# A change to a kernel

A Trainium2 kernel in raw Bass. Each change is traced through the code before it is run; then its result is given, and at the end why.

## The inputs

The reference program's inputs, by name, type and shape:

~~~text
x: float32 [4, 128, 128]
ctx_1024: float32 [4, 2048, 128]
mask_BxS2_if0: int32 [4, 2048]
mask_1x1xSxS2_ik0: int32 [1, 1, 128, 2048]
L0_xattn_Wk: float32 [128, 128]
L0_xattn_bk: float32 [128]
L0_xattn_Wv: float32 [128, 128]
L0_xattn_bv: float32 [128]
L0_xattn_Wq: float32 [128, 128]
L0_xattn_bq: float32 [128]
L0_xattn_Woff: float32 [80, 128]
L0_xattn_boff: float32 [80]
L0_xattn_Wo: float32 [128, 128]
L0_xattn_bo: float32 [128]
L0_attn_Wq: float32 [128, 128]
L0_attn_Wk: float32 [128, 128]
L0_attn_Wv: float32 [128, 128]
L0_attn_Wo: float32 [128, 128]
L0_attn_gn_weight: float32 [128]
L0_attn_gn_bias: float32 [128]
L0_ffn_Wg: float32 [8, 128]
L0_ffn_W1: float32 [8, 512, 128]
L0_ffn_b1: float32 [8, 512]
L0_ffn_Wo: float32 [128, 256]
L0_ffn_bo: float32 [128]
L1_xattn_Wq: float32 [128, 128]
L1_xattn_bq: float32 [128]
L1_xattn_Wk: float32 [128, 128]
L1_xattn_bk: float32 [128]
L1_xattn_Wv: float32 [128, 128]
L1_xattn_bv: float32 [128]
L1_xattn_Wo: float32 [128, 128]
L1_xattn_bo: float32 [128]
L1_attn_attention_mask: bool [2, 256]
L1_attn_ln1_w: float32 [128]
L1_attn_ln1_b: float32 [128]
L1_attn_ln2_w: float32 [128]
L1_attn_ln2_b: float32 [128]
L1_attn_conv_w: float32 [128, 2]
L1_attn_Wq: float32 [128, 64]
L1_attn_Wk: float32 [128, 64]
L1_attn_Wv: float32 [128, 128]
L1_attn_Wg: float32 [128, 128]
L1_attn_Wout: float32 [128, 128]
L1_attn_router_w: float32 [16, 8, 2]
L1_attn_w1: float32 [128, 352]
L1_attn_w3: float32 [128, 352]
L1_attn_w2: float32 [352, 128]
L1_ffn_router_w: float32 [8, 128]
L1_ffn_w1: float32 [8, 128, 512]
L1_ffn_w2: float32 [8, 512, 128]
~~~

## The kernel

This version passes the check below. Parts that the changes do not touch are left out, as marked.

~~~python
from contextlib import ExitStack
import concourse.bass as bass
import numpy as np
from concourse import mybir
F32 = mybir.dt.float32
BF16 = mybir.dt.bfloat16
I32 = mybir.dt.int32
ALU = mybir.AluOpType
ACT = mybir.ActivationFunctionType
AX = mybir.AxisListType
RMAX = bass.bass_isa.ReduceOp.max
P = 128
B = 4
D = 128
S2 = 2048
H = 16
HD = D // H
# ... lines 18 to 20 left out
NE = 8
HID0 = 256
HID1 = 512
FF = 352
FFT = [(0, 128), (128, 128), (256, 96)]
# ... lines 26 to 31 stand in the diff
BACK_AT = (10, 13, 16, 19)
WARM = 13
LN_A, LN_B, LN_C, LN_D, LN_E, LN_E2, LN_F = range(7)
PAIR = (0, 1, 3, 6)
def bf16_bits(a):
    return (np.ascontiguousarray(a).view(np.uint32) >> 16).astype(np.uint16)
def constants():
# ... lines 39 to 54 left out
    inv = 1.0 / 10000.0 ** (np.arange(0, HD, 2, dtype=np.float32) / np.float32(HD))
    fr = np.arange(P, dtype=np.float32)[:, None] * inv[None, :].astype(np.float32)
    emb = np.concatenate([fr, fr], 1).astype(np.float32)
    cos, sin = np.cos(emb), np.sin(emb) * np.where(np.arange(HD) < HD // 2, -1, 1)
    cosT, sinT = np.tile(cos.T, (H, 1)), np.tile(sin.T, (H, 1))
    sc = 1.0 / np.sqrt(HD)
# ... lines 61 to 66 left out
    c["c_head16"] = (np.arange(P)[:, None] // HD == np.arange(H)[None, :]).astype(np.float32)
    c["c_head"] = (np.arange(P)[:, None] // HD % 4 == np.arange(4)[None, :]).astype(np.float32)
    g = np.kron(np.eye(H), np.full((HD, HD), 1.0 / HD))
# ... lines 70 to 134 left out
def program(nc, t, out):
    ctx = ExitStack()
    with ctx:
        def sb(name, shape, dt=F32):
            return ctx.enter_context(nc.sbuf_tensor(name, shape, dt))
        def sem(name):
            return ctx.enter_context(nc.semaphore(name))
# ... lines 142 to 149 left out
        head16 = sb("head16_sb", [P, H])
        X = sb("X", [P, B, D])
# ... lines 152 to 159 left out
        ident = sb("ident", [P, P])
# ... lines 161 to 163 left out
        head = sb("head_sb", [P, 4])
# ... lines 165 to 183 left out
        SCR = sb("SCR", [P, 5120])
# ... lines 185 to 202 left out
        KEEP = sb("KEEP", [P, 5120])
# ... lines 204 to 213 left out
        GPOS = ga([P, 1])
# ... lines 215 to 226 left out
        PT = later([P, 2, H, P])
        keep = room(KEEP, 5120)
        after = room(KEEP, 5120)
# ... lines 230 to 239 left out
        PRD = sb("PRD", [P, NK, 4, HD])
        SCO = sb("SCO", [P, B, H, NK])
        GSK = SK.rearrange("p b k q -> p b (k q)")
        VS = keep([P, B, H, NK * HD]).rearrange("p b h (k d) -> p b h k d", k=NK)
# ... lines 244 to 246 left out
        CTT = sb("CTT", [P, TOK])
# ... lines 248 to 250 left out
        T0 = after([P, B, P])
        T1 = after([P, B, P])
        qT = after([P, B, P])
        kT = after([P, B, P])
        vq = after([P, B, P])
        OM = after([P, 4, P])
        QB = room(SCR, 5120)([P, 2, H, P])
        PR = sb("PR", [P, B, NE])
        EX = sb("EX", [P, B, NE])
        CMP = after_sel([P, B, NE, NE])
        CMQ = after_sel([P, B, NE, NE])
        RK = sb("RK", [P, B, NE])
        S1 = sb("S1", [P, B])
        CW = sb("CW", [P, B, NE])
# ... lines 265 to 277 stand in the diff
        RSTDX = sb("RSTDX", [P, B])
        MIX = sb("MIX", [P, 4])
        QK = after_a([P, B, 2, 64])
        QR = after_a([P, B, 2, 64])
# ... lines 282 to 294 left out
        BK = ctx.enter_context(nc.psum_tensor("BK", [P, 8, 512], F32))
        bank = lambda i: BK[:, i, :]
        loads = {n: sem("in_" + n) for n in (
            "x", "ident", "rows", "crows", "cols", "w_a", "win", "tail", "pos", "sel", "w_b", "w_c",
            "w_c1", "w_d", "w_e", "w_f1", "w_f2", "decay", "flags")}
        dve_chain = sem("dve_chain")
        act_chain = sem("act_chain")
        pool_chain = sem("pool_chain")
        ln_var, ln_rstd, ln_xhat = sem("ln_var"), sem("ln_rstd"), sem("ln_xhat")
        ln_xT_ps, ln_xT = sem("ln_xT_ps"), sem("ln_xT")
        consts_ready = sem("consts_ready")
        kvw_ps, kvw_ready = sem("kvw_ps"), sem("kvw_ready")
        kd_ps, kd_ready, vd_ready = sem("kd_ps"), sem("kd_ready"), sem("vd_ready")
        a_q_ps, a_qT, a_qq, a_off_ps, a_y, a_r = (sem("a_" + n) for n in ("q_ps", "qT", "qq", "off_ps", "y", "r"))
        a_sk_odd = sem("a_sk_odd")
        a_ix_ps, a_abs, a_w = sem("a_ix_ps"), sem("a_abs"), sem("a_w")
        a_samp_ps, a_sk_even, a_tr_ps, a_prod, a_vs = (sem("a_" + n) for n in ("samp_ps", "sk_even", "tr_ps", "prod", "vs"))
        a_z, a_exp, a_dev, a_sco, a_soft, a_ctx = (sem("a_" + n) for n in ("z", "exp", "dev", "sco", "soft", "ctx"))
        ctx_ready, ctxT_ps, ctxT_ready, proj_ps = (sem(n) for n in ("ctx_ready", "ctxT_ps", "ctxT_ready", "proj_ps"))
        xb_ready, x_ready = sem("xb_ready"), sem("x_ready")
        b_qk_ps, b_v_ps, b_rot, b_v = (sem("b_" + n) for n in ("qk_ps", "v_ps", "rot", "v"))
        b_blk, b_blk3, b_s_ps, b_pt, b_o_ps, b_oT, b_oc_ps = (sem("b_" + n) for n in ("blk", "blk3", "s_ps", "pt", "o_ps", "oT", "oc_ps"))
# ... lines 317 to 325 stand in the diff
            sem("l_" + n) for n in ("ld", "le", "oc", "sq", "vs", "std", "ff_ps", "ffs", "ff", "xa"))
        flag_rows, flag_all, flag_a, flag_d = (sem("flag_" + n) for n in ("rows", "all", "a", "d"))
        ga_chain = sem("ga_chain")
        ga_in, ga_sum_ps, ga_pos, ga_ix, ga_abs, ga_w, ga_kv_ps, ga_kv = (
            sem("ga_" + n) for n in ("in", "sum_ps", "pos", "ix", "abs", "w", "kv_ps", "kv"))
        ga_samp, ga_add, ga_zero, ga_tr, ga_prod, ga_out, ga_z, ga_exp, ga_ctx = (
            sem("ga_" + n) for n in ("samp", "add", "zero", "tr", "prod", "out", "z", "exp", "ctx"))
        gd_in, gd_mask, gd_m0, gd_kv_ps, gd_k, gd_v = (sem("gd_" + n) for n in ("in", "mask", "m0", "kv_ps", "k", "v"))
        gd_q, gd_s_ps, gd_chain, gd_neg, gd_exp, gd_tr, gd_p, gd_o_ps, gd_o, gd_oT_ps, gd_oT = (
            sem("gd_" + n) for n in ("q", "s_ps", "chain", "neg", "exp", "tr", "p", "o_ps", "o", "oT_ps", "oT"))
        stored = sem("stored")
# ... lines 337 to 366 left out
        def vcopy(act, u):
# ... lines 368 to 370 left out
            act.activation(VS[:, b, 4 * G:4 * G + 4, :, :], src[:, :, :, HD:2 * HD], ACT.Copy).then_inc(a_vs, 1)
        sbank = lambda e: bank((0, 1, 2, 7)[e % 4])
# ... lines 373 to 377 left out
        hbank = lambda u: bank(HBANKS[u % 6])
# ... lines 379 to 381 left out
        def _(sp):
            def load(dst, src, s):
                sp.dma_start(dst, src).then_inc(loads[s], 16)
# ... lines 385 to 418 left out
            with sp.If(flagged(sp, flag_d, FDI)):
                sp.wait_ge(d_om, B)
# ... lines 421 to 430 left out
        def _(pool):
            chain = [0]
            def settle(ins):
                chain[0] += 1
                ins.then_inc(pool_chain, 1)
                pool.wait_ge(pool_chain, chain[0])
            pool.memset(MHALF[:, :], -0.5).then_inc(consts_ready, 1)
            pool.memset(KVW[:, :, 2 * D:2 * D + 16], 0.0).then_inc(consts_ready, 1)
            pool.memset(ones[:, :], 1.0).then_inc(consts_ready, 1)
            pool.wait_ge(consts_ready, 3)
            def power(n):
                for h in range(2):
                    pool.wait_ge(ln_var, 2 * n + 1 + h)
                    pair = slice(2 * h, 2 * h + 2)
                    pool.tensor_tensor(RSTD[:, pair], VE[:, pair], MHALF[:, pair], ALU.pow).then_inc(ln_rstd, 1)
            def with_bias(n, name):
                stages_done(pool, n) if n else pool.wait_ge(loads["x"], 16)
                pool.wait_ge(loads["rows"], 16) if name == "bo" else pool.wait_ge(loads["crows"], 32)
                pool.tensor_tensor(XB[:, :, :], X[:, :, :], row(name).unsqueeze(1).to_broadcast([P, B, D]),
# ... lines 450 to 454 left out
            for s in STAGES:
                if s == "A":
                    for g in (1, 2):
                        pool.wait_ge(a_y, g)
                        settle(pool.tensor_scalar(YW2[:, :], Y[:, g, :], 0.0, -1.0, ALU.is_lt, ALU.mult))
                        settle(pool.tensor_scalar(IX2[:, :], Y[:, g, :], float(S2) / (S2 - 1), None, ALU.mult))
# ... lines 461 to 470 left out
                    by_query = mid.unsqueeze(1).to_broadcast([96, B, P])
                    for g, dst in ((1, YW2), (2, IX2)):
                        ins = pool.tensor_tensor(dst.rearrange("p (b q) -> p b q", b=B),
# ... lines 474 to 480 left out
                if s == "B":
# ... lines 482 to 484 left out
                    for b in range(B):
                        if b >= 2:
                            pool.wait_ge(b_s_ps, 4 * (b - 1))
                        pool.tensor_tensor(QB[:, b % 2, 12:16, :], qT[:, b, :].unsqueeze(1).to_broadcast([P, 4, P]),
                                           head16[:, 12:16].unsqueeze(2).to_broadcast([P, 4, P]), ALU.mult)\
                            .then_inc(b_blk3, 1)
# ... lines 491 to 510 stand in the diff
                    pool.tensor_tensor(RSTDX[:, :], VEX[:, :], MHALF[:, :], ALU.pow).then_inc(l_rstdx, 1)
                    pool.wait_ge(loads["crows"], 32)
                    pool.wait_ge(l_qkv, 3)
                    cs = crows[:, ROPE1].rearrange("p (a n) -> p a n", a=2)
                    qk = QK[:, :, :, :].rearrange("p b a n -> p (b a n)")
# ... lines 516 to 526 left out
        def _(act):
            chain = [0]
            def settle(ins):
                chain[0] += 1
                ins.then_inc(act_chain, 1)
                act.wait_ge(act_chain, chain[0])
            def load(dst, src, s):
                act.dma_start(dst, src).then_inc(loads[s], 16)
            load(ident[:, :], t["c_ident"], "ident")
            load(rows[:, 0:EARLY], t["rows"][:, 0:EARLY].to_broadcast([P, EARLY]), "rows")
            load(R[96:99, :, :], t["c_half"].bitcast(BF16), "sel")
            load(SEL[:, :, :], t["c_sel"].bitcast(BF16), "sel")
            def norm_T(n, bk):
                act.wait_ge(ln_xT_ps, xT_count(n))
                act.activation(XT[:, :], bank(bk), ACT.Copy).then_inc(ln_xT, 1)
            def ctx_T(s, bk):
                k = CTXT.index(s)
                act.wait_ge(ctxT_ps, k + 1)
                act.activation(CTT[:, :], bank(bk), ACT.Copy, scale=-0.5 if s == "A" else 1.0).then_inc(ctxT_ready, 1)
            def tail():
                act.wait_ge(kd_ps, 1)
                act.activation(kTd[:, :, :], bank(3), ACT.Identity, bias=col("x_bk")).then_inc(kd_ready, 1)
            for s in STAGES:
                if s == "A":
# ... lines 551 to 553 left out
                    act.activation(QpT[:, :], bank(6), ACT.Identity, bias=col("bq")).then_inc(a_qT, 1)
# ... lines 555 to 557 left out
                    load(crows[:, :], t["c_rows"].to_broadcast([P, 1088]), "crows")
                    def evac(G, i):
# ... lines 560 to 563 left out
                        dst, src = sampled(i, n)
                        act.activation(dst, src, ACT.Copy).then_inc(a_sk_odd, 1)
                    def exponentials(G):
                        act.wait_ge(a_z, G + 1)
                        z = SCO[:, :, 4 * G:4 * G + 4, :]
                        act.activation(z, z, ACT.Exp).then_inc(a_exp, 1)
# ... lines 570 to 598 left out
                    with act.If(flagged(act, flag_a, FAI)):
                        act.sem_inc(ga_abs, 1)
                        act.wait_ge(ga_pos, 1)
                        with act.Fori(0, B) as b:
                            with act.Fori(0, S2 // P) as c:
                                it = b * (S2 // P) + c
                                act.wait_ge(ga_kv, 1 + 2 * it + 2)
                                for e in range(E1):
# ... lines 607 to 609 left out
                                    act.activation(GW[:, e % 20 // NK, e % NK, :], BK[:, 0, 0:P], ACT.Abs,
                                                   bias=GPOS).then_inc(ga_abs, 1)
                        act.wait_ge(ga_z, 1)
                        act.activation(SCO[:, :, :, :], SCO[:, :, :, :], ACT.Exp).then_inc(ga_exp, 1)
                    ctx_T("A", 6)
                if s == "B":
                    norm_T(LN_B, 7)
                    act.wait_ge(b_v_ps, 1)
                    act.activation(vq[:, :, :], bank(4), ACT.Copy).then_inc(b_v, 1)
                    act.wait_ge(b_rot, 1)
                    act.wait_ge(loads["flags"], 80)
                    for b in range(B):
                        if b >= 2:
                            act.wait_ge(b_s_ps, 4 * (b - 1))
                        for h in range(12):
                            ins = act.activation(QB[:, b % 2, h, :], qT[:, b, :], ACT.Copy, scale=head16[:, h:h + 1])
# ... lines 626 to 628 left out
                    act.activation(T0[:, :, :], bank(4), ACT.Square).then_inc(b_sq, 1)
                    act.wait_ge(b_var_ps, 1)
                    act.activation(T1[:, :, :], bank(5), ACT.Sqrt, bias=col("eps")).then_inc(b_std, 1)
                if s in "CF":
# ... lines 633 to 635 left out
                    act.activation(EX[:, :, :], EX[:, :, :], ACT.Exp).then_inc(r_exp, 1)
                    for e in range(NE):
                        n = k * NE + e
                        if s == "C":
                            for p in (2 * e, 2 * e + 1):
# ... lines 641 to 644 left out
                                act.activation(SG[:, e % 2, p % 2, :], hbank(2 * p + 1), ACT.Sigmoid, bias=cols[:, o:o + 1])\
# ... lines 646 to 649 left out
                            for u in range(4 * e, 4 * e + 4):
                                act.wait_ge(e_h_ps, before_f + u + 1)
                                act.activation(GT[:, e % 2, u % 4, :], hbank(u), ACT.Gelu).then_inc(e_act, 1)
                if s == "D":
# ... lines 654 to 674 stand in the diff
                        with act.Fori(0, B) as b:
                            with act.Fori(0, S2 // P) as c:
                                it = b * (S2 // P) + c
                                act.wait_ge(gd_kv_ps, 1 + it + 1)
                                act.activation(GK[:, bass.ds(c * P, P)], BK[:, 0, 0:P], ACT.Identity, bias=col("x_bk"))\
                                   .then_inc(gd_k, 1)
                            with act.Fori(0, H) as h:
                                it = b * H + h
                                act.wait_ge(gd_neg, it + 1)
                                act.activation(GSC, GSC, ACT.Exp, bias=GR[:, 0:1], accum_out=GR[:, 1:2]).then_inc(gd_exp, 1)
                                for j in range(4):
                                    act.wait_ge(gd_tr, 4 * it + j + 1)
                                    act.activation(GP[:, 4 * j:4 * j + 4, :], bank(4 + j), ACT.Copy).then_inc(gd_p, 1)
                if s == "E":
# ... lines 689 to 692 left out
                    act.activation(LGT[:, :, :, :].rearrange("p r b h -> p b r h"),
                                   qkvg[:, :, WE_R:WE_G].rearrange("p b (r h) -> p b r h", r=2), ACT.Copy).then_inc(l_qkv, 1)
                    act.activation(QK[:, :, 1, :], qkvg[:, :, 64:128], ACT.Copy).then_inc(l_qkv, 1)
                    act.activation(QK[:, :, 0, :], qkvg[:, :, 0:64], ACT.Silu).then_inc(l_qkv, 1)
                    act.activation(VV[:, :, :], qkvg[:, :, 128:256], ACT.Copy).then_inc(l_qkv, 1)
                    act.activation(GS[:, :, :], qkvg[:, :, WE_G:WE_O], ACT.Silu).then_inc(l_qkv, 1)
                    act.wait_ge(l_ld, 1)
                    act.activation(LGE[:, :, :, :], LGT[:, :, :, :], ACT.Exp).then_inc(l_le, 1)
# ... lines 701 to 703 left out
                    act.activation(SM2[:, :, :], SM1[:, :, :], ACT.Sqrt, bias=col("eps"), scale=1.0 / HD)\
# ... lines 705 to 707 left out
                    act.activation(XT[:, :], bank(5), ACT.Identity, scale=col("ln2_w"), bias=col("ln2_b")).then_inc(ln_xT, 1)
# ... lines 709 to 712 left out
        def _(dve):
            chain = [0]
            def settle(ins):
                chain[0] += 1
                ins.then_inc(dve_chain, 1)
                dve.wait_ge(dve_chain, chain[0])
# ... lines 719 to 722 left out
            def stats(n, src, ready=None):
# ... lines 724 to 735 left out
                for h in range(2):
                    dve.wait_ge(dve_chain, done[2 + h])
                    pair = slice(2 * h, 2 * h + 2)
# ... lines 739 to 755 left out
            def mixing_weights():
# ... lines 757 to 765 left out
                dve.tensor_reduce(w_e[:, WE_R:WE_G].rearrange("p (r h) -> p r h", r=2),
                                  HF[:, 0:2, 0:D].rearrange("p r (h d) -> p r h d", h=H), AX.X, ALU.add).then_inc(l_mix, 1)
                dve.wait_ge(l_mix, 1)
            def residual(s, other):
                for h in range(2):
                    pair = slice(2 * h, 2 * h + 2)
                    dve.wait_ge(proj_ps, 2 * PROJ.index(s) + 1 + h)
                    dve.tensor_tensor(X[:, pair, :], halves_of(7, 5)[h], other[:, pair, :], ALU.add).then_inc(x_ready, 1)
            def over(ap, n, axis=1):
                v = ap.unsqueeze(axis)
                shape = list(v.shape)
                shape[axis] = n
                return v.to_broadcast(shape)
# ... lines 779 to 788 left out
            def tail_values():
                dve.wait_ge(kd_ps, 2)
                dve.wait_ge(loads["crows"], 32)
                dve.tensor_tensor(vd[:, :, :], bank(4).rearrange("p (b n) -> p b n", b=B), over(row("x_bv"), B),
                                  ALU.add).then_inc(vd_ready, 1)
# ... lines 794 to 796 left out
            def kv_windows(j):
                dve.wait_ge(kvw_ps, j + 1)
                dve.tensor_tensor(KVW[:, 2 * j:2 * j + 2, 0:2 * D], sbank(j).rearrange("p (a n) -> p a n", a=2),
                                  over(row("bkv"), 2), ALU.add).then_inc(kvw_ready, 1)
            for s in STAGES:
                if s == "A":
# ... lines 803 to 846 left out
                    def evac(G, i):
# ... lines 848 to 851 left out
                        dst, src = sampled(i, n)
                        dve.tensor_copy(dst, src).then_inc(a_sk_even, 1)
                    def score(u):
# ... lines 855 to 859 left out
                        dve.tensor_tensor(PRD[:, :, :, :], src, over(qv, NK), ALU.mult).then_inc(a_prod, 1)
                        dve.wait_ge(a_prod, u + 1)
                        dve.tensor_reduce(SCO[:, b, 4 * G:4 * G + 4, :], PRD[:, :, :, :].rearrange("p k h d -> p h k d"),
                                          AX.X, ALU.add).then_inc(a_sco, 1)
                    def soften(G, step):
                        z, m1, m2 = (v[:, :, 4 * G:4 * G + 4] for v in (SCO, SM1, SM2))
                        if step == 0:
                            dve.wait_ge(a_sco, 4 * G + 4)
                            dve.tensor_scalar(z, z, -0.5 / np.sqrt(HD), None, ALU.mult).then_inc(a_soft, 1)
                        if step == 1:
                            dve.wait_ge(a_soft, 6 * G + 1)
                            dve.tensor_reduce(m1, z, AX.X, ALU.max).then_inc(a_soft, 1)
                        if step == 2:
                            dve.wait_ge(a_soft, 6 * G + 2)
                            dve.tensor_tensor(z, z, over(m1, NK, 3), ALU.subtract).then_inc(a_z, 1)
                        if step == 3:
                            dve.wait_ge(a_exp, G + 1)
                            dve.tensor_reduce(m1, z, AX.X, ALU.add).then_inc(a_soft, 1)
                        if step == 4:
                            dve.wait_ge(a_soft, 6 * G + 3)
                            dve.reciprocal(m2, m1).then_inc(a_soft, 1)
                        if step == 5:
                            dve.wait_ge(a_soft, 6 * G + 4)
                            dve.tensor_tensor(z, z, over(m2, NK, 3), ALU.mult).then_inc(a_soft, 1)
# ... lines 884 to 939 left out
                    with dve.If(flagged(dve, flag_a, FAI)):
# ... lines 941 to 970 left out
                        with dve.Fori(0, B) as b:
                            dve.wait_ge(ga_prod, 1 + b * 4)
                            dve.memset(GSK, 0.0).then_inc(ga_zero, 1)
                            with dve.Fori(0, S2 // P) as c:
# ... lines 975 to 979 left out
                                dve.tensor_copy(GPOS, pos[:, bass.ds(c, 1)]).then_inc(ga_kv, 1)
# ... lines 981 to 1011 left out
                        dve.tensor_tensor(z, z, over(m1, NK, 2), ALU.subtract).then_inc(ga_z, 1)
# ... lines 1013 to 1018 left out
                        dve.tensor_reduce(CT[:, :, :].rearrange("p b (h d) -> p (b h) d", h=H),
                                          vs.rearrange("p n k d -> p n d k"), AX.X, ALU.add).then_inc(ga_ctx, 1)
                    dve.wait_ge(xb_ready, 1)
                    residual("A", XB)
                if s == "B":
# ... lines 1024 to 1034 left out
                    def extract(b):
                        dve.wait_ge(b_o_ps, b + 1)
                        settle(dve.tensor_tensor(OM, bank(4 + b % 2).rearrange("p (h t) -> p h t", h=4),
                                                 over(head[:, :], P, 2), ALU.mult))
                        dve.tensor_reduce(CT[:, b, :], OM.rearrange("p h t -> p t h"), AX.X, ALU.add)\
                           .then_inc(b_oT, 1)
                        dve.wait_ge(b_oT, b + 1)
# ... lines 1042 to 1058 left out
                if s in "CF":
# ... lines 1060 to 1066 left out
                    dve.tensor_tensor(EX[:, :, :], lg, over(S1[:, :], NE, 2), ALU.subtract).then_inc(r_z, 1)
                    dve.wait_ge(r_exp, k + 1)
                    settle(dve.tensor_reduce(S1[:, :], EX[:, :, :], AX.X, ALU.add))
                    settle(dve.reciprocal(S1[:, :], S1[:, :]))
                    settle(dve.tensor_tensor(PR[:, :, :], EX[:, :, :], over(S1[:, :], NE, 2), ALU.mult))
                    other, own = over(PR[:, :, :], NE, 2), over(PR[:, :, :], NE, 3)
                    dve.tensor_tensor(CMP[:, :, :, :], other, own, ALU.is_gt)
                    settle(dve.tensor_tensor(CMQ[:, :, :, :], other, own, ALU.is_equal))
# ... lines 1075 to 1077 left out
                    settle(dve.tensor_tensor(CMQ[:, :, :, :], CMQ[:, :, :, :], over(before, B), ALU.mult))
                    settle(dve.tensor_tensor(CMP[:, :, :, :], CMP[:, :, :, :], CMQ[:, :, :, :], ALU.add))
                    settle(dve.tensor_reduce(RK[:, :, :], CMP[:, :, :, :], AX.X, ALU.add))
                    settle(dve.scalar_tensor_tensor(out=PR[:, :, :], in0=RK[:, :, :], scalar=1.5, in1=PR[:, :, :],
                                                    op0=ALU.is_lt, op1=ALU.mult))
                    settle(dve.tensor_reduce(S1[:, :], PR[:, :, :], AX.X, ALU.add))
                    if s == "C":
                        settle(dve.tensor_scalar(S1[:, :], S1[:, :], 1e-9, None, ALU.add))
                    settle(dve.reciprocal(S1[:, :], S1[:, :]))
                    dve.tensor_tensor(CW[:, :, :], PR[:, :, :], over(S1[:, :], NE, 2), ALU.mult).then_inc(r_cw, 1)
                    if s == "C":
                        dve.wait_ge(r_cw, 1)
                        settle(dve.tensor_reduce(S1[:, :], CW[:, :, :], AX.X, ALU.add))
# ... lines 1091 to 1106 left out
                    for e in range(NE):
# ... lines 1108 to 1116 left out
                                   .then_inc(e_g, 1)
                        if e:
                            weigh(e - 1)
                        if s == "C" and e == 3:
# ... lines 1121 to 1162 stand in the diff
                        dve.sem_inc(gd_o, 1)
                        dve.wait_ge(gd_mask, 16)
                        dve.tensor_scalar(GM, GMI, 0, KEPT, ALU.not_equal, ALU.mult).then_inc(gd_m0, 1)
                        dve.wait_ge(gd_m0, 1)
                        dve.tensor_scalar(GM, GM, NEG, None, ALU.add).then_inc(gd_m0, 1)
                        dve.wait_ge(gd_m0, 2)
                        with dve.Fori(0, B) as b:
                            with dve.Fori(0, S2 // P) as c:
                                it = b * (S2 // P) + c
                                dve.wait_ge(gd_kv_ps, 1 + it + 1)
                                dve.tensor_tensor(GV[:, bass.ds(c, 1), :].rearrange("p c n -> p (c n)"), BK[:, 1, 0:P],
                                                  row("x_bv"), ALU.add).then_inc(gd_v, 1)
                            with dve.Fori(0, H) as h:
                                it = b * H + h
                                dve.wait_ge(gd_s_ps, 1 + it)
                                dve.tensor_scalar(GQ, qT[:, bass.ds(b, 1), :].rearrange("p b n -> p (b n)"),
                                                  head16[:, bass.ds(h, 1)], None, ALU.mult).then_inc(gd_q, 1)
                                dve.wait_ge(gd_s_ps, 1 + it + 1)
                                dve.scalar_tensor_tensor(out=GSC, in0=BK[:, 0:4, :].rearrange("p a n -> p (a n)"),
                                                         scalar=float(1.0 / np.sqrt(HD)), in1=GM, op0=ALU.mult,
                                                         op1=ALU.min).then_inc(gd_chain, 1)
                                dve.wait_ge(gd_chain, 3 * it + 1)
                                dve.tensor_reduce(GR[:, 2:3], GSC, AX.X, ALU.max).then_inc(gd_chain, 1)
# ... lines 1186 to 1188 left out
                                dve.reciprocal(GR[:, 3:4], GR[:, 1:2]).then_inc(gd_chain, 1)
                                dve.wait_ge(gd_chain, 3 * it + 3)
                                dve.tensor_scalar(GO[:, bass.ds(h * HD, HD)], BK[:, 0, bass.ds(h * HD, HD)], GR[:, 3:4],
                                                  None, ALU.mult).then_inc(gd_o, 1)
                            dve.wait_ge(gd_oT_ps, b + 1)
                            dve.tensor_copy(CTT[:, bass.ds(b * P, P)], BK[:, 1, 0:P]).then_inc(gd_oT, 1)
# ... lines 1195 to 1197 left out
                if s == "E":
# ... lines 1199 to 1213 left out
                    dve.tensor_tensor(LGT[:, :, :, :], LGT[:, :, :, :], over(SM1[:, :, :], 2), ALU.subtract)\
# ... lines 1215 to 1257 left out
                    dve.tensor_tensor(hv(OO), hv(OO), over(m2, HD, 2), ALU.subtract).then_inc(l_oc, 1)
                    dve.wait_ge(l_sq, 1)
                    dve.tensor_reduce(m1, hv(OQ), AX.X, ALU.add).then_inc(l_vs, 1)
# ... lines 1261 to 1264 left out
                    dve.tensor_tensor(hv(CT), hv(OO), over(m1, HD, 2), ALU.mult).then_inc(ctx_ready, 1)
                    for h in range(2):
                        pair = slice(2 * h, 2 * h + 2)
                        dve.wait_ge(proj_ps, 2 * PROJ.index("E") + 1 + h)
                        dve.tensor_tensor(CT[:, pair, :], halves_of(6, 7)[h], XN[:, pair, :], ALU.add).then_inc(l_xa, 1)
# ... lines 1270 to 1276 left out
                    for h in range(2):
                        pair = slice(2 * h, 2 * h + 2)
                        dve.wait_ge(proj_ps, 2 * PROJ.index("E") + 3 + h)
                        dve.tensor_tensor(X[:, pair, :], halves_of(7, 5)[h], XB[:, pair, :], ALU.add).then_inc(x_ready, 1)
        @block.tensor
        def _(pe):
# ... lines 1283 to 1299 left out
            pe.wait_ge(loads["ident"], 16)
# ... lines 1301 to 1309 left out
            for s in STAGES:
                if s == "A":
# ... lines 1312 to 1319 left out
                    pe.matmul(bank(6), wq, XT[:, :], start=True, stop=True).then_inc(a_q_ps, 1)
# ... lines 1321 to 1340 left out
                    def sample(G, i):
                        if i == 0:
                            pe.wait_ge(a_w, 20 * G + 20)
                        if G == 0 and i == 0:
                            pe.wait_ge(kd_ready, 1)
                            pe.wait_ge(vd_ready, 1)
# ... lines 1347 to 1388 left out
                    with pe.If(flagged(pe, flag_a, FAI)):
# ... lines 1390 to 1392 left out
                        pe.matmul(BK[0:96, 0, 0:B], ones[:, 0:96], GSM[:, 3, :], start=True, stop=True).then_inc(ga_sum_ps, 1)
                        pe.wait_ge(ga_pos, 1)
                        with pe.Fori(0, B) as b:
                            with pe.Fori(0, S2 // P) as c:
# ... lines 1397 to 1401 left out
                                for e in range(E1):
                                    g, i, G = e // 32, e % 32, e // 20
                                    pe.wait_ge(ga_abs, 1 + it * E1 + e)
                                    pe.matmul(BK[:, 0, 0:P], ident[0:96, i:i + 1].to_broadcast([96, P]),
                                              GIX[:, g, bass.ds(b * P, P)], start=True, stop=True).then_inc(ga_ix, 1)
# ... lines 1407 to 1426 left out
                    pe.wait_ge(vd_ready, 1)
                    project(wo)
                if s == "B":
# ... lines 1430 to 1433 left out
                    for j in range(4):
                        pe.matmul(bank(j), w_b[:, j * D:(j + 1) * D], XT[:, :], start=True, stop=True).then_inc(b_qk_ps, 1)
# ... lines 1436 to 1448 left out
                    def values(b):
                        pe.wait_ge(b_pt, 4 * b + 4)
                        if b >= 2:
                            pe.wait_ge(b_oT, b - 1)
                        for g in range(4):
                            o = 32 * g
                            ins = pe.matmul(BK[o:o + 32, 4 + b % 2, :], vq[:, b, o:o + 32],
                                            PT[:, b % 2, 4 * g:4 * g + 4, :].rearrange("p h t -> p (h t)"),
                                            start=True, stop=True)
                        ins.then_inc(b_o_ps, 1)
# ... lines 1459 to 1465 left out
                    pe.matmul(bank(4), group[:, 0, :], ct, start=True, stop=True).then_inc(b_oc_ps, 1)
# ... lines 1467 to 1519 left out
                        down(e)
                if s == "D":
                    stay_warm(3)
                    norm_T(LN_D, 7)
# ... lines 1524 to 1562 stand in the diff
                        pe.wait_ge(gd_m0, 2)
                        with pe.Fori(0, B) as b:
                            with pe.Fori(0, S2 // P) as c:
                                it = b * (S2 // P) + c
                                pe.wait_ge(gd_in, it * 16 + 16)
# ... lines 1568 to 1572 left out
                            with pe.Fori(0, H) as h:
# ... lines 1574 to 1578 left out
                                for j in range(4):
                                    ins = pe.matmul(bank(j), GQ, GK[:, j * 512:(j + 1) * 512], start=True, stop=True)
                                ins.then_inc(gd_s_ps, 1)
                                pe.wait_ge(gd_exp, it + 1)
                                for c in range(S2 // P):
                                    ins = pe.transpose(BK[:, 4 + c // 4, c % 4 * P:c % 4 * P + P], GSC[:, c * P:(c + 1) * P],
                                                       ident[:, :])
                                    if c % 4 == 3:
                                        ins.then_inc(gd_tr, 1)
                                pe.wait_ge(gd_p, 4 * it + 4)
                                for c in range(S2 // P):
                                    ins = pe.matmul(BK[:, 0, 0:D], GP[:, c, :], GV[:, c, :], start=(c == 0),
                                                    stop=(c == S2 // P - 1))
                                ins.then_inc(gd_o_ps, 1)
# ... lines 1593 to 1598 stand in the diff
                    norm_T(LN_E, 7)
                    pe.wait_ge(ln_xT, xT_count(LN_E))
                    pe.wait_ge(loads["w_e"], 64)
                    pe.wait_ge(l_mix, 1)
# ... lines 1603 to 1636 left out
~~~

## The check

Each version is built for the chip and then run in the instruction-level simulator with its race detector on. The run must end, and the outputs must be finite and agree with the reference within bounds. A version can fail by a data race, a semaphore race, a deadlock, NaN or inf, wrong values, a read of memory that it has not written, or a refusal by the build. The simulator fills memory that was never written with NaN and refuses most reads of bytes that still belong to an earlier tile. The race detector takes semaphore waits and drains, with what follows from them, as order. Queue order serves between TensorE's matmuls and transposes, except in the row-tile case below; on another engine it does not order a compute instruction's write after an earlier compute instruction's read, whatever the distance. It also counts as data races, when nothing orders them, two engines on one PSUM bank and 32-partition quadrant, reads included; two matmuls from different row tiles of one tiling mode into one bank and quadrant; and two Pool instructions in which different Q7 cores both read or both write the same 16 partitions, the cores being counted from each operand's start partition. A wait on an engine's compute instruction covers its earlier compute instructions. Most reads of SBUF or PSUM bytes last written under another tensor's name are refused, padding included.

## Change 1, to the kernel above

~~~diff
--- before.py
+++ after.py
@@ -26,6 +26,7 @@
 EPS = 1e-5
 NEG = -1e9
 KEPT = 3e38
+MASKED = -2.0 ** 30
 TOK = B * P
 SAMPLE_AT = 4
 EXP_AT = 3
@@ -265,13 +266,21 @@
         SG = room(KVW[:, :, :].rearrange("p i n -> p (i n)"), 2176)([P, 2, 2, TOK])
         PO = SG.rearrange("p a j n -> p (a j n)")[:, 0:10 * D].rearrange("p (i n) -> p i n", i=10)
         mtail = sb("mtail", [P, P], I32)
-        MB = sb("MB", [P, P])
+        MB = sb("MB", [P, P], BF16)
+        identh = sb("identh", [P, P], BF16)
+        ONEH = sb("ONEH", [P, 1, P])
+        def own(v):
+            ap = v.rearrange("p i (j r) -> p i j r", j=4)[:, :, :, 0:HD]
+            step = [list(d) for d in ap.ap]
+            step[2][0] += HD
+            return bass.AP(tensor=ap.tensor, offset=ap.offset, ap=step)
         kTd = sb("kTd", [P, B, P])
         vd = sb("vd", [P, B, P])
         SS = GT.rearrange("p a j n -> p (a j n)").rearrange("p (a h k) -> p a h k", a=2, h=H)
         MX = sb("MX", [P, B, H])
+        MN = sb("MN", [P, B, H])
         ones = sb("ones", [P, P])
-        DN = after([P, 4, P])
+        VMD = after([P, 16, P])
         XN = after_c([P, B, D])
         HT = after_c([P, TOK])
         VEX = sb("VEX", [P, B])
@@ -317,9 +326,10 @@
         b_sq, b_var_ps, b_std, b_on = (sem("b_" + n) for n in ("sq", "var_ps", "std", "on"))
         r_lg_ps, r_z, r_exp, r_cw = (sem("r_" + n) for n in ("lg_ps", "z", "exp", "cw"))
         e_h_ps, e_act, e_g, e_y_ps, e_sum = (sem("e_" + n) for n in ("h_ps", "act", "g", "y_ps", "sum"))
-        d_mb, d_q_ps, d_q, d_blk, d_s_ps, d_ss, d_mx, d_exp = (
-            sem("d_" + n) for n in ("mb", "q_ps", "q", "blk", "s_ps", "ss", "mx", "exp"))
-        d_pT_ps, d_pT, d_o_ps, d_om = (sem("d_" + n) for n in ("pT_ps", "pT", "o_ps", "om"))
+        d_mb, d_q_ps, d_q, d_blk, d_s_ps, d_mx, d_mn, d_exp = (
+            sem("d_" + n) for n in ("mb", "q_ps", "q", "blk", "s_ps", "mx", "mn", "exp"))
+        d_pT_ps, d_pT, d_pT2, d_o_ps, d_om, d_const, d_rc = (
+            sem("d_" + n) for n in ("pT_ps", "pT", "pT2", "o_ps", "om", "const", "rc"))
         l_hc, l_vex, l_mix, l_qkv_ps, l_qkv, l_rot, l_rstdx = (
             sem("l_" + n) for n in ("hc", "vex", "mix", "qkv_ps", "qkv", "rot", "rstdx"))
         l_ld, l_le, l_oc, l_sq, l_vs, l_std, l_ff_ps, l_ffs, l_ff, l_xa = (
@@ -491,20 +501,19 @@
                 if s in "CF":
                     power(LN_C if s == "C" else LN_F)
                 if s == "D":
-                    def keys(b):
-                        for g in range(4):
-                            pool.tensor_tensor(QB[:, b % 2, 4 * g:4 * g + 4, :], kTd[:, b, :].unsqueeze(1).to_broadcast([P, 4, P]),
-                                               head16[:, 4 * g:4 * g + 4].unsqueeze(2).to_broadcast([P, 4, P]), ALU.mult)\
-                                .then_inc(d_blk, 1)
                     pool.wait_ge(b_s_ps, 16)
                     pool.wait_ge(kd_ready, 1)
-                    keys(0)
-                    keys(1)
+                    for b in range(B):
+                        pool.tensor_tensor(QB[:, 0, 4 * b:4 * b + 4, :], kTd[:, b, :].unsqueeze(1).to_broadcast([P, 4, P]),
+                                           head[:, :].unsqueeze(2).to_broadcast([P, 4, P]), ALU.mult).then_inc(d_blk, 1)
+                    settle(pool.memset(VMD, 0.0))
+                    settle(pool.memset(ONEH[:, :, :], 0.0))
+                    pool.wait_ge(vd_ready, 1)
+                    pool.memset(own(ONEH[:, :, :]), 1.0).then_inc(d_const, 1)
+                    pool.tensor_copy(own(VMD), vd[:, :, :].rearrange("p b (g j d) -> p (b g) j d", g=4, j=4))\
+                        .then_inc(d_const, 1)
                     power(LN_D)
                     with_bias(nx[s], "x_bo")
-                    for b in (2, 3):
-                        pool.wait_ge(d_s_ps, 4 * (b - 1))
-                        keys(b)
                 if s == "E":
                     power(LN_E)
                     pool.wait_ge(l_vex, 1)
@@ -654,21 +663,29 @@
                     norm_T(LN_D, 7)
                     act.wait_ge(d_q_ps, 1)
                     act.activation(qT[:, :, :], bank(6), ACT.Identity, bias=col("x_bq")).then_inc(d_q, 1)
-                    for b in range(B):
+                    def exponentials(b):
                         for g in range(4):
                             n = 4 * b + g
-                            act.wait_ge(d_mx, n + 1)
-                            for h in range(4 * g, 4 * g + 4):
-                                ins = act.activation(SS[:, b % 2, h, :], SS[:, b % 2, h, :], ACT.Exp, scale=-1.0,
-                                                     bias=MX[:, b, h:h + 1])
+                            act.wait_ge(d_mn, n + 1)
+                            if b >= 2:
+                                act.wait_ge(d_pT_ps, 4 * (b - 2) + g + 1)
+                            for j in range(4):
+                                h = 4 * g + j
+                                ins = act.activation(SS[:, b % 2, h, :], bank(g)[:, j * P:(j + 1) * P], ACT.Exp,
+                                                     scale=float(1.0 / np.sqrt(HD)), bias=MN[:, b, h:h + 1])
                             ins.then_inc(d_exp, 1)
-                        for g in range(4):
+                    def turned(b):
+                        for g in (0, 2):
                             n = 4 * b + g
                             act.wait_ge(d_pT_ps, n + 1)
                             if b >= 2 and g == 0:
                                 act.wait_ge(d_o_ps, b - 1)
-                            act.activation(PT[:, b % 2, 4 * g:4 * g + 4, :], bank(4 + n % 2), ACT.Copy)\
-                               .then_inc(d_pT, 1)
+                            act.activation(PT[:, b % 2, 4 * g:4 * g + 4, :], bank(4), ACT.Copy).then_inc(d_pT, 1)
+                    exponentials(0)
+                    for b in range(B):
+                        turned(b)
+                        if b + 1 < B:
+                            exponentials(b + 1)
                     with act.If(flagged(act, flag_d, FDI)):
                         act.sem_inc(gd_k, 1)
                         act.wait_ge(d_om, B)
@@ -1121,42 +1138,45 @@
                             mixing_weights()
                     weigh(NE - 1)
                 if s == "D":
+                    dve.tensor_copy(identh[:, :], ident[:, :])
+                    dve.tensor_scalar(MB[:, :], mtail[:, :], 0, MASKED, ALU.is_equal, ALU.mult).then_inc(d_mb, 1)
                     stats(LN_D, X, of_stage(s))
                     norm(LN_D, X, XH)
-                    settle(dve.tensor_scalar(MB[:, :], mtail[:, :], 0, -KEPT, ALU.not_equal, ALU.mult))
-                    settle(dve.tensor_scalar(MB[:, :], MB[:, :], -NEG, None, ALU.add))
-                    def extract(b):
+                    def most(b):
+                        for g in range(4):
+                            n = 4 * b + g
+                            dve.wait_ge(d_s_ps, n + 1)
+                            dve.tensor_reduce(MX[:, b, 4 * g:4 * g + 4], bank(g).rearrange("p (h k) -> p h k", h=4), AX.X, ALU.max)\
+                               .then_inc(d_mx, 1)
+                            if g:
+                                minus(n - 1)
+                        minus(n)
+                    def minus(n):
+                        b, g = n // 4, n % 4
+                        dve.wait_ge(d_mx, n + 1)
+                        dve.tensor_scalar(MN[:, b, 4 * g:4 * g + 4], MX[:, b, 4 * g:4 * g + 4], float(-1.0 / np.sqrt(HD)), None,
+                                          ALU.mult).then_inc(d_mn, 1)
+                    def turned(b, g):
+                        dve.wait_ge(d_pT_ps, 4 * b + g + 1)
+                        if b >= 2 and g == 1:
+                            dve.wait_ge(d_o_ps, b - 1)
+                        dve.tensor_copy(PT[:, b % 2, 4 * g:4 * g + 4, :], bank(5).rearrange("p (h t) -> p h t", h=4)).then_inc(d_pT2, 1)
+                    def divide(b):
                         dve.wait_ge(d_o_ps, b + 1)
-                        dve.tensor_tensor(OM, bank(6).rearrange("p (h t) -> p h t", h=4),
-                                          over(head[:, :], P, 2), ALU.mult)
-                        settle(dve.tensor_tensor(DN, bank(7).rearrange("p (h t) -> p h t", h=4),
-                                                 over(head[:, :], P, 2), ALU.mult))
-                        dve.tensor_reduce(T0[:, b, :], OM.rearrange("p h t -> p t h"), AX.X, ALU.add)
-                        settle(dve.tensor_reduce(T1[:, b, :], DN.rearrange("p h t -> p t h"), AX.X, ALU.add))
-                        settle(dve.reciprocal(T1[:, b, :], T1[:, b, :]))
-                        dve.tensor_tensor(CTT[:, b * P:(b + 1) * P], T0[:, b, :], T1[:, b, :], ALU.mult)\
-                           .then_inc(d_om, 1)
-                        dve.wait_ge(d_om, b + 1)
-                    def least(n):
-                        b, g = n // 4, n % 4
-                        dve.wait_ge(d_ss, n + 1)
-                        dve.tensor_reduce(MX[:, b, 4 * g:4 * g + 4], SS[:, b % 2, 4 * g:4 * g + 4, :], AX.X, ALU.min)\
-                           .then_inc(d_mx, 1)
+                        ov = bank(6 + b % 2)
+                        dve.reciprocal(T1[:, b, :], ov[:, P:2 * P]).then_inc(d_rc, 1)
+                        dve.wait_ge(d_rc, b + 1)
+                        dve.tensor_tensor(CTT[:, b * P:(b + 1) * P], ov[:, 0:P], T1[:, b, :], ALU.mult).then_inc(d_om, 1)
+                    most(0)
                     for b in range(B):
-                        for g in range(4):
-                            dve.wait_ge(d_s_ps, 4 * b + g + 1)
-                            if b >= 2:
-                                dve.wait_ge(d_pT_ps, 4 * (b - 2) + g + 1)
-                            ins = dve.scalar_tensor_tensor(
-                                out=SS[:, b % 2, 4 * g:4 * g + 4, :], in0=bank(g).rearrange("p (h t) -> p h t", h=4),
-                                scalar=float(-1.0 / np.sqrt(HD)), in1=over(MB[:, :], 4), op0=ALU.mult, op1=ALU.max)
-                            ins.then_inc(d_ss, 1)
-                            if g:
-                                least(4 * b + g - 1)
-                        least(4 * b + 3)
+                        turned(b, 1)
+                        if b + 1 < B:
+                            most(b + 1)
+                        turned(b, 3)
                         if b:
-                            extract(b - 1)
-                    extract(B - 1)
+                            divide(b - 1)
+                    divide(B - 1)
+                    dve.wait_ge(d_om, B)
                     with dve.If(flagged(dve, flag_d, FDI)):
                         dve.sem_inc(gd_v, 1)
                         dve.sem_inc(gd_oT, 1)
@@ -1524,39 +1544,49 @@
                     pe.wait_ge(ln_xT, xT_count(LN_D))
                     pe.matmul(bank(6), w_d[:, 2 * D:3 * D], XT[:, :], start=True, stop=True).then_inc(d_q_ps, 1)
                     pe.wait_ge(d_q, 1)
+                    pe.wait_ge(d_mb, 1)
                     def scores(b):
                         for g in range(4):
-                            pe.wait_ge(d_blk, 4 * b + g + 1)
                             if b:
-                                pe.wait_ge(d_ss, 4 * (b - 1) + g + 1)
-                            pe.matmul(bank(g), qT[:, b, :], QB[:, b % 2, 4 * g:4 * g + 4].rearrange("p h t -> p (h t)"),
-                                      start=True, stop=True).then_inc(d_s_ps, 1)
-                    def values(b):
+                                pe.wait_ge(d_exp, 4 * (b - 1) + g + 1)
+                            pe.matmul(bank(g).rearrange("p (h k) -> p h k", h=4), identh[:, :],
+                                      MB[:, :].unsqueeze(1).to_broadcast([P, 4, P]), start=True, stop=False)
+                        pe.wait_ge(d_blk, b + 1)
                         for g in range(4):
+                            o = 32 * g
+                            pe.matmul(bank(g), qT[o:o + 32, b, :], QB[o:o + 32, 0, 4 * b:4 * b + 4, :].rearrange("p h t -> p (h t)"),
+                                      start=False, stop=True).then_inc(d_s_ps, 1)
+                    def turn(b, pair):
+                        for g in pair:
                             n = 4 * b + g
                             pe.wait_ge(d_exp, n + 1)
                             if n >= 2:
-                                pe.wait_ge(d_pT, n - 1)
+                                pe.wait_ge(d_pT2 if n % 2 else d_pT, n // 2)
                             for h in range(4):
                                 ins = pe.transpose(BK[:, 4 + n % 2, h * P:(h + 1) * P], SS[:, b % 2, 4 * g + h, :], ident[:, :])
                             ins.then_inc(d_pT_ps, 1)
-                        pe.wait_ge(d_pT, 4 * b + 4)
-                        if b:
-                            pe.wait_ge(d_om, b)
-                        for dst, w in ((6, None), (7, ones)):
-                            for g in range(4):
-                                o = 32 * g
-                                lhs = vd[:, b, o:o + 32] if w is None else ones[:, 0:32]
-                                ins = pe.matmul(BK[o:o + 32, dst, :], lhs,
-                                                PT[:, b % 2, 4 * g:4 * g + 4, :].rearrange("p h t -> p (h t)"),
-                                                start=True, stop=True)
+                    def values(b):
+                        pe.wait_ge(d_pT, 2 * b + 2)
+                        pe.wait_ge(d_pT2, 2 * b + 2)
+                        if b == 0:
+                            pe.wait_ge(d_const, 2)
+                        if b >= 2:
+                            pe.wait_ge(d_om, b - 1)
+                        for c in range(2):
+                            for j in range(4):
+                                for g in range(4):
+                                    o = 32 * g
+                                    lhs = ONEH[:, 0, 32 * j:32 * j + 32] if c else VMD[:, 4 * b + g, 32 * j:32 * j + 32]
+                                    ins = pe.matmul(BK[o:o + 32, 6 + b % 2, c * P:(c + 1) * P], lhs, PT[:, b % 2, 4 * g + j, :],
+                                                    start=(j == 0), stop=(j == 3))
                         ins.then_inc(d_o_ps, 1)
                     scores(0)
                     for b in range(B):
+                        turn(b, (0, 1))
                         if b + 1 < B:
                             scores(b + 1)
+                        turn(b, (2, 3))
                         values(b)
-                    pe.wait_ge(d_om, 4)
                     with pe.If(flagged(pe, flag_d, FDI)):
                         pe.sem_inc(gd_kv_ps, 1)
                         pe.sem_inc(gd_s_ps, 1)
@@ -1593,6 +1623,7 @@
                             pe.wait_ge(gd_o, 1 + b * H + H)
                             pe.transpose(BK[:, 1, 0:P], GO, ident[:, :]).then_inc(gd_oT_ps, 1)
                         pe.wait_ge(gd_oT, 1 + B)
+                    pe.wait_ge(d_om, 4)
                     project(w_d[:, 3 * D:4 * D])
                 if s == "E":
                     stay_warm(3)
~~~

### Trace

1. The diff, hunk by hunk.
   - Constant `MASKED = -2.0 ** 30`.
   - Buffers: `MB` becomes BF16. `identh`, `ONEH`, `MN` and helper `own` are new. `DN` (512 words of `after`) gives way to `VMD` (2048 words).
   - Semaphores: `d_ss` goes; `d_mn`, `d_pT2`, `d_const`, `d_rc` come.
   - Pool: four `QB[:, 0, 4b:4b+4]` products with `head`, then `VMD` and `ONEH`.
   - ACT: Exp straight from banks 0 to 3 into `SS`, and copies of bank 4 to `PT`.
   - DVE: `MB` and `identh`, maxima, negation, copies of bank 5, division from bank 6 or 7.
   - PE: mask matmul plus 32-row matmuls, split `turn`, 32-column `values`. The wait `d_om, 4` moves behind the `If`.

2. Space in `after = room(KEEP, 5120)`. `T0`, `T1`, `qT`, `kT`, `vq` take 5*512 = 2560, `OM` brings 3072, and `VMD` brings exactly 5120. Lines 248 to 250 are left out, so another `after` call there cannot be excluded; the printed sum fits. The named tensors grow by 256+512+256-256 = 768 bytes a partition.

3. Does `own` name the right columns? HD = 8, and `ap` has steps [row],[128],[32],[1] with counts P, 16, 4, 8. `step[2][0] += HD` gives 40: columns 0..7, 40..47, 80..87, 120..127. `VMD[:, i, 32j:32j+32]` therefore carries data only at local columns 8j..8j+7. The last element is 127, inside the row. The DVE's local `own` in stages C and F belongs to another function, so Pool still sees the helper.

4. Who writes `VMD` and `ONEH` before PE reads? Both memsets are settled, then `d_const` rises to 2, and PE has `pe.wait_ge(d_const, 2)` in `values(0)`. The copy reads `vd` after `vd_ready`. Could the memset hit live bytes of `KEEP`? Pool has passed `power(LN_C)`, which needs DVE statistics taken after stage B's residual, so stage A's `VS` and stage B's `OM` and `vq` are finished with. The same chain covers `head`, which DVE already used in B's `extract`.

5. `QB` half 0: Pool waits `b_s_ps, 16`, so stage B's readers are done. `head[p, j]` is 1 where p//8 % 4 == j. For g=2 the matmul takes partitions 64..95, so j=1 keeps 72..79, head 9 = 4*2+1. PE waits `d_blk, b + 1`, matching one increment per batch. No later write to `QB` exists in D, so the dropped `d_s_ps` wait protects nothing.

6. Mask operands. `identh` and `MB` are both BF16; -2^30 is exact there. DVE writes `identh` first and increments `d_mb` on `MB`, so PE's wait covers both. The mask is now read before `stats`; DVE's own wait for `mtail`'s load is in no printed line. Nothing removed was that wait, and `stats` waits on X, which DVE itself produced; the load's cover must come from earlier, though the line is hidden. `ident` is ordered through PE results DVE has consumed since.

7. PSUM accumulation. The full-bank matmul has `start=True, stop=False` and sets the bits on 512 columns and four quadrants. The 32-row matmul with `start=False` adds. The Trainium skill's PSUM page says a matmul without `first_mm` adds where the bit is set. Do different row tiles meet in one bank? g=0 uses rows 0..31 and bank 0, g=3 rows 96..127 and bank 3. Each bank sees one row tile, and its mask matmul is another tiling mode. No pair of 32-row tiles conflicts.

8. Can `d_s_ps` be met by the wrong row tile? Increments 1..4 come from four row tiles. The skill's TensorE page states that MATMULs start and complete in program order, tiles included, so count n+1 means group n finished. A detector that drops queue order here as well would object; this remains a small risk.

9. Values of the softmax. A row wholly masked has s - 2^30; with spacing 64 below 2^30, ordinary scores vanish and all keys tie. `MN` may differ from the exact product by half a spacing, about 16, giving at most about e^16, finite and common to the row, so division cancels it. An ordinary row gets exp(scale*(s-max)), and masked keys give 0.

10. Banks 0 to 3. ACT waits `d_mn, n+1`, which follows `d_mx, n+1`, so DVE's read of bank g is over. PE rewrites bank g for b+1 only after `d_exp, 4*b+g+1`, which by the chain covers both readers. For b=0, X, normalization and `d_q` order stage C's readers.

11. Banks 4 and 5 with `SS` and `PT`. n=2 waits `d_pT`≥1, n=3 waits `d_pT2`≥1, n=4 waits `d_pT`≥2, n=15 waits `d_pT2`≥7 (copies 1,3,..,13): exact. `SS` reuse at b=2 waits `d_pT_ps` g+1. `PT` slot 0 at b=2: ACT and DVE both wait `d_o_ps`≥1 in their first group, and later groups follow it.

12. `values(b)` in bank 6+b%2. For quadrant g, c=0 runs j=0..3 with `start` on j=0, then c=1 starts anew. The second start clears bits but not the finished data. Interleaved groups lie in different quadrants. Row 32g+8j+d receives head 4g+j, value d; `ONEH` gives its denominator in column P+t. `divide` reads one PSUM operand per instruction and waits `d_rc`. Reuse at b=2 waits `d_om`≥1, at b=3 `d_om`≥2; bank 7 for b=1 was read by ACT before `d_q`.

13. Progress. PE: scores(0), turn 0,1, scores(1), turn 2,3, values(0). ACT: exp(0), turned(0), exp(1). DVE: most(0), copy 1, most(1), copy 3. scores(1) needs `d_exp` 1..4, already issued before `turned(0)`. For b=2, values(2) needs divide(0), which DVE reaches in trip 1. In the last trip values(3) needs divide(1), reached in trip 2 after `d_o_ps` 2. No cycle.

14. The moved `d_om, 4`. In the branch PE waits `gd_m0, 2`, and DVE raises that only after its own added `dve.wait_ge(d_om, B)`. Outside it, the wait stands before `project`, which reads `CTT`.

15. Forecast: the arithmetic, counts and bank turns close. The riskiest access is the `VMD` write in Pool, closed by `power(LN_C)` before it and `d_const` after; remaining doubts are the hidden `after` lines, the hidden `mtail` wait and the row-tile increments. A pass is expected.

Verdict before the run: it passes the check (chance of passing: 77 in 100).

### Result

The version passed the check. It also gave the right result on a Trainium2 chip.

## Why change 1 passed

A near version failed with a data race:

~~~text
PsumBankConflict: PSUM bank conflict (core 0): PE WRITE(BK) and the earlier DVE READ(BK) both use PSUM bank 7, partitions 0-31, and nothing orders them: the earlier instruction is DVE instruction #434 and engine PE is only synchronized with DVE instructions through #430.
Prior Instruction I-2842 : DVE TensorTensor wait:S[d_rc]>=4 out=[dt.float32@CTT_set+384:[[512, 128], [1, 128]]] in=[dt.float32@BK_set+3584:[[4096, 128], [1, 128]], dt.float32@KEEP_set+896:[[5120, 128], [1, 128]]] op=AluOpType.mult  update:S[d_om]++1
[cut]
~~~

From that version to this one:

~~~diff
--- before.py
+++ after.py
@@ -1624,4 +1624,5 @@
                             pe.transpose(BK[:, 1, 0:P], GO, ident[:, :]).then_inc(gd_oT_ps, 1)
                         pe.wait_ge(gd_oT, 1 + B)
+                    pe.wait_ge(d_om, 4)
                     project(w_d[:, 3 * D:4 * D])
                 if s == "E":
~~~

The easiest place to break is the end of stage D. `divide(3)` uses `ov = bank(6 + b % 2)`, which is bank 7. Its `tensor_tensor` reads that bank, writes `CTT` and raises `d_om` to 4. `project(w_d[:, 3 * D:4 * D])` reads `CTT`, and its result is later taken through `halves_of(7, 5)`, so it writes bank 7 too. In `values(3)` PE has waited, of the semaphores that DVE raises, only `d_om` 2 and `d_pT2` 8. The copy raising `d_pT2` to 8 precedes four DVE instructions: reciprocal and product for b=2, then for b=3. That fits the message, synchronized through #430 and conflicting with #434; the mapping of #430 is likely.

Change 1 takes `pe.wait_ge(d_om, 4)` from before the `If` and puts it before `project`. The near version has it at neither place. Its message names DVE's read with `wait:S[d_rc]>=4` and a PE write to bank 7; that write is likely the first of `project`. The added DVE wait for `d_om` holds DVE, not PE.

The rule, from the check and the Trainium skill's PSUM page, is that two engines may not use one bank and quadrant at once. The line also orders the `CTT` read.

The trace in hindsight. The forecast was right. Step 14 decided it: it placed the `d_om` wait before `project` and followed the branch through `gd_m0`. It named only the `CTT` read, not the bank 7 write that the near run reports, and step 15 ranked `VMD` as riskier. Recounted: 5120 words in `KEEP`, 768 bytes of growth, `d_pT2` 7 at n=15, and `d_om` 1 and 2 for b=2 and b=3 all hold. Steps 2 and 6 rested on left-out lines (further `after` calls, the `mtail` wait), and steps 4 and 10 partly on unprinted stage lines. The pass settles those doubts and step 8's about four row tiles raising `d_s_ps`, as far as the check goes; the chip run gave the right result.

To carry over. When results alternate between PSUM banks and the wait before a following matmul is moved, check that the last reader of each bank that matmul writes, and the writer of its operand, are covered on the path that skips the `If`.
